# A change to a kernel

A Trainium2 kernel in raw Bass. Each change is traced through the code before it is run; then its result is given, and at the end why.

## The inputs

From the reference program:

~~~python
kernel_name = 'mk_cond_seq_d4_seqx_r4_36b2bd'
~~~

The reference program's inputs, by name, type and shape:

~~~text
x: float32 [64, 64, 256]
cond_256: float32 [64, 64]
L0_cond_norm_w: float32 [256, 64]
L0_cond_up_w: float32 [2048, 256]
L0_cond_down_w: float32 [256, 1024]
L1_cond_attn_gamma_w: float32 [256, 64]
L1_cond_attn_beta_w: float32 [256, 64]
L1_cond_W_q: float32 [256, 256]
L1_cond_W_k: float32 [256, 256]
L1_cond_W_v: float32 [256, 256]
L1_cond_W_o: float32 [256, 256]
L1_cond_attn_alpha_w: float32 [256, 64]
L1_cond_ffn_gamma_w: float32 [256, 64]
L1_cond_ffn_beta_w: float32 [256, 64]
L1_cond_gate_w: float32 [1024, 256]
L1_cond_hidden_w: float32 [1024, 256]
L1_cond_out_w: float32 [256, 1024]
L1_cond_out_b: float32 [256]
L1_cond_ffn_alpha_w: float32 [256, 64]
L2_cond_weight: float32 [256]
L2_cond_bias: float32 [256]
L2_cond_lin_w: float32 [256, 64]
L2_cond_lin_b: float32 [256]
L3_cond_Wd: float32 [128, 256]
L3_cond_bd: float32 [128]
L3_cond_Wu: float32 [256, 128]
L3_cond_bu: float32 [256]
L3_cond_Wdd: float32 [32768, 64]
L3_cond_bdd: float32 [32768]
L3_cond_Wdu: float32 [32768, 64]
L3_cond_bdu: float32 [32768]
~~~

## The kernel

This version passes the check below. Parts that the changes do not touch are left out, as marked.

~~~python
from contextlib import ExitStack
import numpy as np
import concourse.bass as bass
from concourse import mybir
F32 = mybir.dt.float32
F32R = mybir.dt.float32r
BF16 = mybir.dt.bfloat16
I32 = mybir.dt.int32
ALU = mybir.AluOpType
ACT = mybir.ActivationFunctionType
AX = mybir.AxisListType
P = 128
NB, L, D = 64, 64, 256
C = 64
FF = 1024
BN = 128
DC = D // P
FC = FF // P
TILES = NB * L // P
# ... lines 20 to 23 left out
SCORE_SCALE = (16 / 256) ** 0.5
C_NORM, C_AG, C_AB, C_AA, C_FG, C_FB, C_FA, C_LIN = range(8)
def wait(eng, sem, value):
    if isinstance(value, int) and value <= 0:
        return
    eng.wait_ge(sem, value)
def exists(index, count):
    return not isinstance(index, int) or 0 <= index < count
def at(index, size=1):
    if isinstance(index, int):
        return slice(index, index + size)
# ... lines 35 to 43 stand in the diff
    for n in range(blocks - peeled, blocks + after):
        body(n, n % 2)
def three_pass(tensor, out, stationary, moving, start, stop):
    (s_hi, s_lo), (m_hi, m_lo) = stationary, moving
    tensor.matmul(out, s_hi, m_hi, start=start, stop=False)
    tensor.matmul(out, s_hi, m_lo, start=False, stop=False)
    return tensor.matmul(out, s_lo, m_hi, start=False, stop=stop)
def build(nc, x, cond_t, cond_w, vectors, masks, w_up, w_down, w_attn, w_ffn, w_hyper, w_base, out):
    scratch = nc.dram_tensor("adapter_weights", (P, HYPER), F32, kind="Internal").ap()
    x_tiles = x.rearrange("(i p) d -> p i d", p=P)
    out_tiles = out.rearrange("(i p) d -> p i d", p=P)
    with ExitStack() as whole:
        def sem(name):
            return whole.enter_context(nc.semaphore(name))
        def sbuf(stack, name, shape, dtype=F32):
            return stack.enter_context(nc.sbuf_tensor(name, shape, dtype))
        def psum(stack, name, shape, dtype=F32):
            return stack.enter_context(nc.psum_tensor(name, shape, dtype))
        X = sbuf(whole, "X", [P, TILES, D])
        ident = sbuf(whole, "ident", [P, P])
        vec = sbuf(whole, "vec", [P, 11])
        out_b, l2_w, l2_b, lin_b, b_up = (vec[:, 2 * i:2 * i + 2] for i in range(5))
        b_down = vec[:, 10:11]
        mask = sbuf(whole, "mask", [P, 2])
        CT = sbuf(whole, "CT", [P, 8, DC, NB])
        l2_w2 = sbuf(whole, "l2_w2", [P, DC])
        sumsq = sbuf(whole, "sumsq", [P, TILES])
        rstd = sbuf(whole, "rstd", [P, TILES])
        mean = sbuf(whole, "mean", [P, TILES])
        var = sbuf(whole, "var", [P, TILES])
        newton = sbuf(whole, "newton", [P, 3, TILES])
        stats = sbuf(whole, "stats", [P, TILES, 6])
        base = sbuf(whole, "base", [P, 2, D])
        w_scale = sbuf(whole, "w_scale", [P, 1])
        warm = sbuf(whole, "warm", [P, 1])
        neg_magic = sbuf(whole, "neg_magic", [P, 1])
        wb_hi = sbuf(whole, "wb_hi", [P, 4, 2, D], F32R)
        wb_lo = sbuf(whole, "wb_lo", [P, 4, 2, D], F32R)
        rsqrt_step = sem("rsqrt_step")
        rsqrt_count = [0]
        def rsqrt_all(dve, source, scale, eps):
            half_i, nh, y = newton[:, 0].bitcast(I32), newton[:, 1], newton[:, 2]
            t = newton[:, 0]
            def step(ins):
                rsqrt_count[0] += 1
                ins.then_inc(rsqrt_step, 1)
                dve.wait_ge(rsqrt_step, rsqrt_count[0])
            step(dve.tensor_scalar(y, source, scale, eps, ALU.mult, ALU.add))
            step(dve.tensor_scalar(half_i, y.bitcast(I32), 1, None, ALU.logical_shift_right))
            step(dve.tensor_scalar(nh, y, -0.5, None, ALU.mult))
            step(dve.tensor_scalar(y.bitcast(I32), half_i, -1.0, RSQRT_SEED, ALU.mult, ALU.add))
            for i in range(3):
                step(dve.tensor_tensor(t, y, y, ALU.mult))
                step(dve.tensor_tensor(t, t, nh, ALU.mult))
                step(dve.scalar_tensor_tensor(out=(rstd[:, :] if i == 2 else y), in0=t, scalar=1.5, in1=y,
                                              op0=ALU.add, op1=ALU.mult))
        scope_a = ExitStack()
        wa_hi = sbuf(scope_a, "wa_hi", [P, DC, 2 * FF], F32R)
        wa_lo = sbuf(scope_a, "wa_lo", [P, DC, 2 * FF], F32R)
# ... lines 103 to 123 stand in the diff
        s_zero, s_ident, s_ones, s_step = sem("s_zero"), sem("s_ident"), sem("s_ones"), sem("s_step")
# ... lines 125 to 142 stand in the diff
                pool.memset(ident[:, :], 0.0).then_inc(s_ident, 1)
                pool.memset(ones[:, :], 1.0).then_inc(s_ones, 1)
                pool.memset(neg_magic[:, :], -MAGIC).then_inc(s_ones, 1)
# ... lines 146 to 181 stand in the diff
                                        cond_in[:, :], start=True, stop=True)
                ins.then_inc(s_ct, 1)
                pe.wait_ge(s_ones, 2)
                pe.wait_ge(s_abs, 1)
# ... lines 186 to 192 stand in the diff
                    dve.wait_ge(s_step, steps[0])
                dve.wait_ge(down_ld, 16)
                dve.tensor_reduce(abs_sum[:, :], down_in[:, :], AX.X, ALU.add,
                                  apply_absolute_value=True).then_inc(s_abs, 1)
                dve.wait_ge(s_wsum, 1)
                step(dve.tensor_scalar(w_scale[:, :], mean_ps[:, 0:1], 1.0 / (D * FF), 1e-5, ALU.mult, ALU.max))
                step(dve.reciprocal(w_rec[:, :], w_scale[:, :]))
# ... lines 200 to 229 stand in the diff
            h = sbuf(s, "a_h", [P, DC, 512])
            h_hi = sbuf(s, "a_h_hi", [P, 2, DC, 512], F32R)
            h_lo = sbuf(s, "a_h_lo", [P, 2, DC, 512], F32R)
            gelu = sbuf(s, "a_gelu", [P, 2, 512])
            prod = sbuf(s, "a_prod", [P, 2, FF])
            quant = sbuf(s, "a_quant", [P, 2, FF])
            q_t = sbuf(s, "a_q_t", [P, 2, FC, P], BF16)
            absmax = sbuf(s, "a_absmax", [P, 2])
            q_step = sbuf(s, "a_q_step", [P, 2])
            q_inv = sbuf(s, "a_q_inv", [P, 2])
            y_scale = sbuf(s, "a_y_scale", [P, 4])
# ... lines 241 to 249 left out
            xn_ready, norm_turned, h_made, hi_made, lo_made = (
                sem("a_xn_ready"), sem("a_norm_turned"), sem("a_h_made"), sem("a_hi_made"), sem("a_lo_made"))
            up_done, gelu_done, prod_done, absmax_done, small_done, quant_done = (
                sem("a_up_done"), sem("a_gelu_done"), sem("a_prod_done"), sem("a_absmax_done"),
                sem("a_small_done"), sem("a_quant_done"))
            q_turned, qt_made, down_done, resid_done, sq_done = (
                sem("a_q_turned"), sem("a_qt_made"), sem("a_down_done"), sem("a_resid_done"), sem("a_sq_done"))
            hy_ld = [sem(f"a_hy_ld{i}") for i in range(2)]
            hy_st = [sem(f"a_hy_st{i}") for i in range(2)]
            hy_hi_made, hy_lo_made, hy_done, hy_ev_act, hy_ev_dve = (
                sem("a_hy_hi_made"), sem("a_hy_lo_made"), sem("a_hy_done"), sem("a_hy_ev_act"), sem("a_hy_ev_dve"))
            BLOCKS = TILES // 4
# ... lines 262 to 267 stand in the diff
                    def body(n, odd):
                        for t in range(4):
                            T = n * 4 + t
                            if exists(T, TILES):
                                load(T, t % 2)
                            if exists(T - 3, TILES):
                                wait(sp, hy_ev_act, T - 2)
                                wait(sp, hy_ev_dve, T - 2)
                                sp.dma_start(scratch[:, at((T - 3) * 1024, 1024)],
                                             hy_out[:, (t + 1) % 2]).then_inc(hy_st[(t + 1) % 2], 16)
                    pipeline(sp, 0, BLOCKS, 1, body)
                    for i in range(2):
                        sp.wait_ge(hy_st[i], 16 * TILES // 2)
                @block.gpsimd
                def _(pool):
                    def body(n, odd):
                        for t in range(4):
                            T = n * 4 + t
                            if exists(T, TILES):
                                pool.wait_ge(hy_hi_made, T + 1)
                                wait(pool, hy_done, 2 * (T - 1))
                                pool.tensor_tensor(hy_lo[:, t % 2], hy_in[:, t % 2], hy_hi[:, t % 2].bitcast(F32),
                                                   ALU.subtract).then_inc(hy_lo_made, 1)
                            if t == 2 and exists(n + 1, BLOCKS):
# ... lines 292 to 301 stand in the diff
                            if exists(T - 2, TILES):
                                wait(act, q_turned, T - 1)
                                wait(act, down_done, T - 3)
                                act.activation(q_t[:, t % 2], tr_ps[:, :, :].rearrange("p a (b c) -> p (a b) c", c=P),
                                               ACT.Identity, bias=neg_magic[:, 0:1]).then_inc(qt_made, 1)
                            if exists(T, TILES):
                                act.wait_ge(up_done, 2 * T + 1)
                                wait(act, prod_done, 2 * T - 1)
                                act.activation(gelu[:, 0], u_ps[:, 1], ACT.Gelu).then_inc(gelu_done, 1)
                                act.wait_ge(hy_ld[t % 2], (n * 2 + t // 2 + 1) * 16)
                                wait(act, hy_done, 2 * (T - 1))
                                wait(act, hy_lo_made, T - 1)
                                act.activation(hy_hi[:, t % 2], hy_in[:, t % 2], ACT.Identity).then_inc(hy_hi_made, 1)
                                act.wait_ge(up_done, 2 * T + 2)
                                wait(act, prod_done, 2 * T)
                                act.activation(gelu[:, 1], u_ps[:, 3], ACT.Gelu).then_inc(gelu_done, 1)
                            if exists(T - 1, TILES):
                                act.wait_ge(hy_done, 2 * (T - 1) + 1)
                                if exists(T - 3, TILES):
                                    act.wait_ge(hy_st[(t + 1) % 2], ((n * 4 + t - 1 - (t + 1) % 2) // 2 if isinstance(n, int)
                                                                     else n * 2 + (t - 1 - (t + 1) % 2) // 2) * 16)
                                act.activation(hy_out[:, (t + 1) % 2, 0:512], hy_ps[:, :], ACT.Copy,
                                               scale=0.1).then_inc(hy_ev_act, 1)
                            if t == 2 and exists(n + 1, BLOCKS):
                                wait(act, h_made, n + 2)
                                wait(act, up_done, 8 * n)
                                wait(act, lo_made, n)
                                act.activation(h_hi[:, 1 - odd], h[:, :, :], ACT.Identity).then_inc(hi_made, 1)
                            if exists(T - 3, TILES):
                                wait(act, resid_done, T - 2)
# ... lines 332 to 338 stand in the diff
                        for t in range(4):
                            T = n * 4 + t
                            if t == 0 and exists(n + 1, BLOCKS):
                                wait(dve, norm_turned, n + 1)
                                for i in range(4):
                                    tile = (n + 1) * 4 + i
                                    ins = dve.tensor_scalar(xn[:, i], X[:, at(tile)], rstd[:, at(tile)], None, ALU.mult)
                                ins.then_inc(xn_ready, 1)
                            if exists(T, TILES):
                                dve.wait_ge(gelu_done, 2 * T + 1)
                                wait(dve, quant_done, T - 1)
                                dve.tensor_tensor(prod[:, t % 2, 0:512], u_ps[:, 0], gelu[:, 0], ALU.mult).then_inc(prod_done, 1)
                            if t == 1 and exists(n + 1, BLOCKS):
                                dve.wait_ge(norm_turned, n + 2)
                                wait(dve, lo_made, n + 1)
                                for c in range(DC):
                                    ins = dve.tensor_tensor(
                                        h[:, c].rearrange("p (b l) -> p b l", l=L),
                                        tr_ps[:, c].rearrange("p (b l) -> p b l", l=L),
                                        CT[:, C_NORM, c, at((n + 1) * 8, 8)].unsqueeze(2).to_broadcast([P, 8, L]), ALU.mult)
                                ins.then_inc(h_made, 1)
                            if exists(T - 2, TILES):
                                wait(dve, down_done, T - 1)
                                dve.scalar_tensor_tensor(out=X[:, at(T - 2)], in0=y_ps[:, 0:D].unsqueeze(1),
                                                         scalar=y_scale[:, (t + 2) % 4:(t + 2) % 4 + 1], in1=X[:, at(T - 2)],
                                                         op0=ALU.mult, op1=ALU.add).then_inc(resid_done, 1)
                            if exists(T, TILES):
                                dve.wait_ge(gelu_done, 2 * T + 2)
                                dve.tensor_tensor(prod[:, t % 2, 512:FF], u_ps[:, 2], gelu[:, 1], ALU.mult).then_inc(prod_done, 1)
                                dve.wait_ge(prod_done, 2 * T + 2)
                                dve.tensor_reduce(absmax[:, t % 2:t % 2 + 1], prod[:, t % 2], AX.X, ALU.max,
                                                  apply_absolute_value=True).then_inc(absmax_done, 1)
                            if exists(T - 1, TILES):
                                dve.wait_ge(hy_done, 2 * (T - 1) + 2)
                                if exists(T - 3, TILES):
                                    dve.wait_ge(hy_st[(t + 1) % 2], ((n * 4 + t - 1 - (t + 1) % 2) // 2 if isinstance(n, int)
                                                                     else n * 2 + (t - 1 - (t + 1) % 2) // 2) * 16)
                                dve.tensor_scalar(hy_out[:, (t + 1) % 2, 512:1024], hy_ps[:, :], 0.1, None,
                                                  ALU.mult).then_inc(hy_ev_dve, 1)
                            if exists(T, TILES):
                                r = t % 2
                                dve.wait_ge(absmax_done, T + 1)
                                dve.tensor_scalar(q_step[:, r:r + 1], absmax[:, r:r + 1], 1e-5, 1.0 / 127.0,
                                                  ALU.max, ALU.mult).then_inc(small_done, 1)
                                dve.wait_ge(small_done, 2 * T + 1)
                                dve.reciprocal(q_inv[:, r:r + 1], q_step[:, r:r + 1]).then_inc(small_done, 1)
                                dve.tensor_tensor(y_scale[:, t:t + 1], q_step[:, r:r + 1], w_scale[:, :], ALU.mult)
                                dve.wait_ge(small_done, 2 * T + 2)
# ... lines 387 to 393 stand in the diff
                        wait(pe, prod_done, 2 * T - 1 + half)
                        if t == 0 and half == 0:
                            wait(pe, hi_made, n + 1)
                            wait(pe, lo_made, n + 1)
                        tok = slice(t * P, (t + 1) * P)
                        for which in range(2):
                            cols = slice(which * FF + half * 512, which * FF + half * 512 + 512)
                            for c in range(DC):
                                ins = three_pass(pe, u_ps[:, 2 * half + which],
                                                 (h_hi[:, odd, c, tok], h_lo[:, odd, c, tok]),
                                                 (wa_hi[:, c, cols], wa_lo[:, c, cols]), c == 0, c == DC - 1)
                        ins.then_inc(up_done, 1)
                    def hyper(T, t, half):
# ... lines 407 to 411 left out
                        cols = slice(half * 512, half * 512 + 512)
                        three_pass(pe, hy_ps[:, :], (hc_hi[:, :], hc_lo[:, :]),
                                   (hy_hi[:, t % 2, cols], hy_lo[:, t % 2, cols]), True, True).then_inc(hy_done, 1)
                    def body(n, odd):
                        for t in range(4):
                            T = n * 4 + t
                            if exists(T, TILES):
                                up(T, n, odd, t, 0)
                            if exists(T - 2, TILES):
# ... lines 421 to 432 left out
                            if exists(T - 1, TILES):
                                hyper(T - 1, t + 1, 0)
                            if exists(T, TILES):
                                up(T, n, odd, t, 1)
                            if exists(T - 1, TILES):
# ... lines 438 to 446 left out
                    pipeline(pe, 1, BLOCKS, 1, body)
        scope_a.close()
        if DEBUG == "A":
            return return_after_a(nc, X, out_tiles, whole)
        scope_bc = ExitStack()
        wc_hi = sbuf(scope_bc, "wc_hi", [P, 6 * FF], F32R)
        wc_lo = sbuf(scope_bc, "wc_lo", [P, 6 * FF], F32R)
        with ExitStack() as s:
            TOK = 256
            SEQ = TOK // L
            BLOCKS = NB // SEQ
# ... lines 458 to 479 left out
            PIECE = 6 * FF // BLOCKS
# ... lines 481 to 487 left out
            O_SUMS = slice(0, 4 * 34)
            xn_ready, norm_turned, hg_made, h_made, hi_made, lo_made = (
                sem("b_xn_ready"), sem("b_norm_turned"), sem("b_hg_made"), sem("b_h_made"), sem("b_hi_made"), sem("b_lo_made"))
            q_done, k_done, v_done = sem("b_q_done"), sem("b_k_done"), sem("b_v_done")
            q_hi_made, q_lo_made, k_hi_made, k_lo_made = sem("b_q_hi_made"), sem("b_q_lo_made"), sem("b_k_hi_made"), sem("b_k_lo_made")
            v_made = sem("b_v_made")
            km_in = [sem(f"b_km_in{i}") for i in range(2)]
            KM = 8 * 16
            score_done, max_done, shift_done, exp_done = sem("b_score_done"), sem("b_max_done"), sem("b_shift_done"), sem("b_exp_done")
            p_turned, pt_made, pv_done, recip_done, on_made = (
                sem("b_p_turned"), sem("b_pt_made"), sem("b_pv_done"), sem("b_recip_done"), sem("b_on_made"))
            o_turned, o_hi_made, o_lo_made = sem("b_o_turned"), sem("b_o_hi_made"), sem("b_o_lo_made")
            proj_done, yt_made, y_turned, resid_done, sq_done = (
                sem("b_proj_done"), sem("b_yt_made"), sem("b_y_turned"), sem("b_resid_done"), sem("b_sq_done"))
            v_init, wc_made_hi, wc_made_lo = sem("b_v_init"), sem("b_wc_hi"), sem("b_wc_lo")
            wc_ld = [sem(f"b_wc_ld{i}") for i in range(2)]
            v_in = [sem(f"b_v_in{i}") for i in range(2)]
            VM = 4 * 16
            with nc.Block() as block:
                @block.sync
                def _(sp):
                    sp.wait_ge(v_init, 5)
                    def body(n, odd):
                        nxt = 1 - odd
                        if exists(n, BLOCKS):
                            wait(sp, wc_made_lo, n - 1)
                            sp.dma_start(wc_in[:, odd], w_ffn[:, at(n * PIECE, PIECE)]).then_inc(wc_ld[odd], 16)
                        if exists(n + 1, BLOCKS):
                            for part, made, masked in ((k_hi, k_hi_made, km_hi), (k_lo, k_lo_made, km_lo)):
                                wait(sp, made, n + 2)
                                for j in range(4):
                                    rows = slice(32 * j, 32 * (j + 1))
                                    sp.dma_start(masked[rows, nxt, j].rearrange("p a b -> p (a b)").bitcast(F32),
                                                 part[rows, :, :].rearrange("p a b -> p (a b)").bitcast(F32)).then_inc(km_in[nxt], 16)
                            wait(sp, v_made, n + 2)
                            for half in range(2):
                                for j in range(2):
                                    sp.dma_start(v_bd[j * L:(j + 1) * L, nxt, half:SEQ:2, j, 0:16].rearrange("p i a b -> p i (a b)"),
                                                 v_raw[half * L:(half + 1) * L, :, j * P:(j + 1) * P]).then_inc(v_in[nxt], 16)
                    pipeline(sp, 1, BLOCKS, 0, body)
                @block.gpsimd
                def _(pool):
# ... lines 530 to 536 left out
                    def body(n, odd):
                        if exists(n + 2, BLOCKS):
# ... lines 539 to 541 left out
                            pool.tensor_tensor(h4, h4, CT[:, C_AB, :, seqs].unsqueeze(3).to_broadcast([P, DC, SEQ, L]),
                                               ALU.add).then_inc(h_made, 1)
                            wait(pool, hi_made, n + 3)
                            pool.tensor_tensor(h_lo[:, odd], h[:, :, :], h_hi[:, odd].bitcast(F32),
                                               ALU.subtract).then_inc(lo_made, 1)
                        if exists(n, BLOCKS):
                            wait(pool, wc_made_hi, n + 1)
                            pool.tensor_tensor(wc_lo[:, at(n * PIECE, PIECE)], wc_in[:, odd],
                                               wc_hi[:, at(n * PIECE, PIECE)].bitcast(F32), ALU.subtract).then_inc(wc_made_lo, 1)
                    pipeline(pool, 2, BLOCKS, 0, body)
                @block.scalar
                def _(act):
                    act.activation(warm[:, :], ident[:, 0:1], ACT.Exp)
                    def body(n, odd):
                        nxt = 1 - odd
                        for b in range(SEQ):
                            B = n * SEQ + b
                            if exists(B - 4, NB):
# ... lines 560 to 562 left out
                                act.activation(o_hi[:, nxt, :, b * L:(b + 1) * L], ot_ps[:, 0:P].rearrange("p (a l) -> p a l", l=L),
                                               ACT.Identity).then_inc(o_hi_made, 1)
                            if exists(B - 1, NB):
                                wait(act, p_turned, B)
                                wait(act, pv_done, B - 2)
                                act.activation(prob_t[:, (b + 1) % 2].rearrange("p a b -> p (a b)"), pt_ps[:, :],
                                               ACT.Identity).then_inc(pt_made, 1)
                            if exists(B, NB):
# ... lines 571 to 574 left out
                            if b == 3 and exists(n + 3, BLOCKS):
# ... lines 576 to 578 left out
                                for i in range(2):
                                    tile = (n + 3) * 2 + i
                                    ins = act.activation(xn[:, i:i + 1], X[:, at(tile)], ACT.Identity, scale=rstd[:, at(tile)])
                                ins.then_inc(xn_ready, 1)
                            if b == 0 and exists(n + 1, BLOCKS):
                                wait(act, k_done, n + 2)
                                wait(act, km_in[odd], of_parity(n, odd) * KM)
                                act.activation(k_hi[:, :, :].rearrange("p a b -> p (a b)"), g_ps[1][:, :], ACT.Identity).then_inc(k_hi_made, 1)
# ... lines 587 to 593 left out
                            if b == 2 and exists(n + 2, BLOCKS):
# ... lines 595 to 597 left out
                                act.activation(h_hi[:, odd], h[:, :, :], ACT.Identity).then_inc(hi_made, 1)
                            if b == 2 and exists(n + 1, BLOCKS):
                                wait(act, v_done, n + 2)
                                wait(act, v_in[odd], of_parity(n, odd) * VM)
                                act.activation(v_raw[:, :, :].rearrange("p a b -> p (a b)"), g_ps[1][:, :], ACT.Identity).then_inc(v_made, 1)
                            if b == 3 and exists(n - 2, BLOCKS):
                                wait(act, resid_done, n - 1)
                                wait(act, sq_done, n - 2)
                                for i in range(2):
                                    ins = act.activation(sq[:, i], X[:, at((n - 2) * 2 + i)], ACT.Square,
                                                         accum_out=sumsq[:, at((n - 2) * 2 + i)])
                                ins.then_inc(sq_done, 1)
                            if b == 3 and exists(n, BLOCKS):
                                wait(act, wc_ld[odd], of_parity(n, odd) * 16)
                                act.activation(wc_hi[:, at(n * PIECE, PIECE)], wc_in[:, odd], ACT.Identity).then_inc(wc_made_hi, 1)
                    pipeline(act, 3, BLOCKS, 2, body, peeled=4)
                @block.vector
                def _(dve):
                    def body(n, odd):
                        nxt = 1 - odd
                        for b in range(SEQ):
                            B = n * SEQ + b
                            if b == 1 and exists(n + 2, BLOCKS):
                                wait(dve, norm_turned, n + 3)
                                wait(dve, lo_made, n + 2)
                                dve.tensor_tensor(h[:, :, :].rearrange("p c (b l) -> p c b l", l=L),
                                                  tr_ps[:, :].rearrange("p (c b l) -> p c b l", c=DC, l=L),
                                                  CT[:, C_AG, :, at((n + 2) * SEQ, SEQ)].unsqueeze(3).to_broadcast([P, DC, SEQ, L]),
                                                  ALU.mult).then_inc(hg_made, 1)
                            if exists(B, NB):
# ... lines 628 to 630 left out
                                dve.tensor_reduce(s_max[:, b % 2], scores, AX.X, ALU.max).then_inc(max_done, 1)
                            if exists(B - 4, NB):
                                wait(dve, o_hi_made, B - 3)
                                dve.tensor_tensor(o_lo[:, nxt, :, b * L:(b + 1) * L], ot_ps[:, 0:P].rearrange("p (a l) -> p a l", l=L),
                                                  o_hi[:, nxt, :, b * L:(b + 1) * L].bitcast(F32), ALU.subtract).then_inc(o_lo_made, 1)
                            if exists(B, NB):
                                wait(dve, exp_done, B - 1)
                                wait(dve, max_done, B + 1)
                                dve.tensor_tensor(shifted[:, b % 2], scores, s_max[:, b % 2].unsqueeze(2).to_broadcast([P, 8, L]),
                                                  ALU.subtract).then_inc(shift_done, 1)
                            if b == 1 and exists(n + 1, BLOCKS):
                                wait(dve, k_hi_made, n + 2)
                                wait(dve, km_in[odd], of_parity(n, odd) * KM)
                                dve.tensor_tensor(k_lo[:, :, :].rearrange("p a b -> p (a b)"), g_ps[1][:, :],
                                                  k_hi[:, :, :].rearrange("p a b -> p (a b)").bitcast(F32), ALU.subtract).then_inc(k_lo_made, 1)
                            if b >= 2 and exists(n + 1, BLOCKS):
                                half = b - 2
                                wait(dve, q_hi_made, n + 2)
                                dve.scalar_tensor_tensor(out=q_lo[:, nxt, :, half], in0=g_ps[0][:, :].rearrange("p (a t) -> p a t", t=L),
                                                         scalar=mask[:, half:half + 1], in1=q_hi[:, nxt, :, half].bitcast(F32),
                                                         op0=ALU.mult, op1=ALU.subtract).then_inc(q_lo_made, 1)
# ... lines 652 to 656 left out
                            if b == 0 and exists(n - 2, BLOCKS):
                                wait(dve, proj_done, n - 1)
                                wait(dve, y_turned, n - 2)
                                dve.tensor_tensor(y_t[:, :, :].rearrange("p c (b l) -> p c b l", l=L),
                                                  tr_ps[:, :].rearrange("p (c b l) -> p c b l", c=DC, l=L),
                                                  CT[:, C_AA, :, at((n - 2) * SEQ, SEQ)].unsqueeze(3).to_broadcast([P, DC, SEQ, L]),
                                                  ALU.mult).then_inc(yt_made, 1)
                            if exists(B - 2, NB):
                                wait(dve, o_turned, B - 3)
                                wait(dve, recip_done, B - 1)
                                dve.tensor_tensor(o_norm[:, b % 2], sums[:, :, 0:16],
                                                  recip[:, b % 2].unsqueeze(2).to_broadcast([P, 8, 16]), ALU.mult).then_inc(on_made, 1)
                            if b == 2 and exists(n - 2, BLOCKS):
                                wait(dve, y_turned, n - 1)
                                xs = X[:, at((n - 2) * 2, 2)]
                                dve.tensor_tensor(xs, tr_ps[:, :].rearrange("p (i d) -> p i d", d=D), xs, ALU.add).then_inc(resid_done, 1)
# ... lines 673 to 770 left out
        with ExitStack() as s:
# ... lines 772 to 787 left out
            xn_ready, norm_turned, hg_made, h_made, hi_made, lo_made = (
                sem("c_xn_ready"), sem("c_norm_turned"), sem("c_hg_made"), sem("c_h_made"), sem("c_hi_made"), sem("c_lo_made"))
            up_done, silu_done, prod_done, act_hi_made, act_lo_made, down_done = (
                sem("c_up_done"), sem("c_silu_done"), sem("c_prod_done"), sem("c_act_hi_made"), sem("c_act_lo_made"), sem("c_down_done"))
            yt_made, y_turned, resid_done = sem("c_yt_made"), sem("c_y_turned"), sem("c_resid_done")
            with nc.Block() as block:
                @block.gpsimd
                def _(pool):
                    def body(n, odd):
                        if exists(n + 1, BLOCKS):
                            wait(pool, hi_made, n + 2)
                            pool.tensor_tensor(h_lo[:, 1 - odd], h[:, :, :], h_hi[:, 1 - odd].bitcast(F32),
                                               ALU.subtract).then_inc(lo_made, 1)
                    pipeline(pool, 1, BLOCKS, 0, body)
                @block.scalar
                def _(act):
                    act.activation(warm[:, :], ident[:, 0:1], ACT.Silu)
                    def body(n, odd):
                        for m in range(FC):
# ... lines 807 to 811 left out
                            if exists(M - 1, STEPS):
                                wait(act, prod_done, M)
                                wait(act, down_done, M - 4)
                                act.activation(act_hi[:, (m + 3) % 4], act_f[:, (m + 1) % 2], ACT.Identity).then_inc(act_hi_made, 1)
                            if m == 3 and exists(n + 1, BLOCKS):
# ... lines 817 to 819 left out
                                act.activation(h_hi[:, 1 - odd], h[:, :, :], ACT.Identity).then_inc(hi_made, 1)
                    pipeline(act, 1, BLOCKS, 1, body)
                @block.vector
                def _(dve):
                    rsqrt_all(dve, sumsq[:, :], 1.0 / D, 1e-6)
                    def body(n, odd):
                        for m in range(FC):
                            M = n * FC + m
                            if exists(M, STEPS):
# ... lines 829 to 831 left out
                                dve.tensor_tensor(act_f[:, m % 2], u_ps[:, 2 * (m % 2) + 1], silu[:, m % 2], ALU.mult).then_inc(prod_done, 1)
                            if exists(M - 1, STEPS):
                                wait(dve, act_hi_made, M)
                                dve.tensor_tensor(act_lo[:, (m + 3) % 4], act_f[:, (m + 1) % 2], act_hi[:, (m + 3) % 4].bitcast(F32),
                                                  ALU.subtract).then_inc(act_lo_made, 1)
# ... lines 837 to 842 left out
                            if m == 2 and exists(n + 1, BLOCKS):
# ... lines 844 to 847 left out
                                dve.tensor_tensor(h4, tr_ps[:, :, :].rearrange("p c (b l) -> p c b l", l=L),
                                                  CT[:, C_FG, :, seqs].unsqueeze(3).to_broadcast([P, DC, SEQ, L]), ALU.mult).then_inc(hg_made, 1)
                                wait(dve, hg_made, n + 2)
                                dve.tensor_tensor(h4, h4, CT[:, C_FB, :, seqs].unsqueeze(3).to_broadcast([P, DC, SEQ, L]),
                                                  ALU.add).then_inc(h_made, 1)
# ... lines 853 to 861 left out
                            if m == 4 and exists(n - 1, BLOCKS):
                                wait(dve, y_turned, n)
                                xs = X[:, at((n - 1) * 4, 4)]
                                dve.tensor_tensor(xs, tr_ps[:, :, :].rearrange("p a (i d) -> p (a i) d", d=D), xs, ALU.add).then_inc(resid_done, 1)
# ... lines 866 to 872 left out
                def _(pe):
                    def body(n, odd):
                        for m in range(FC):
                            M = n * FC + m
                            cols = slice(m * P, (m + 1) * P)
# ... lines 878 to 916 left out
        with ExitStack() as s:
# ... lines 918 to 931 left out
            w_ld = [sem(f"d_w_ld{i}") for i in range(2)]
            stored = [sem(f"d_stored{i}") for i in range(2)]
            stat_step, wd_made, wu_made = sem("d_stat_step"), sem("d_wd_made"), sem("d_wu_made")
            xn_ready, norm_turned, xt_made, down_done, relu_done, up_done, yt_made, y_turned, res_made = (
                sem("d_xn_ready"), sem("d_norm_turned"), sem("d_xt_made"), sem("d_down_done"), sem("d_relu_done"),
                sem("d_up_done"), sem("d_yt_made"), sem("d_y_turned"), sem("d_res_made"))
            with nc.Block() as block:
                @block.sync
                def _(sp):
                    def body(n, odd):
                        if exists(n, BLOCKS):
                            wait(sp, down_done, n - 1)
# ... lines 944 to 946 left out
                            wait(sp, up_done, n - 1)
                            sp.dma_start(wu[:, odd], scratch[at(NB + n * SEQ, SEQ), :].rearrange("b (p f) -> p b f", p=P)).then_inc(w_ld[odd], 16)
                        if exists(n - 2, BLOCKS):
                            wait(sp, res_made, n - 1)
                            sp.dma_start(out_tiles[:, at((n - 2) * 4, 4), :], result[:, odd]).then_inc(stored[odd], 16)
                    pipeline(sp, 0, BLOCKS, 2, body)
                    for i in range(2):
                        sp.wait_ge(stored[i], 16 * BLOCKS // 2)
                LOADS = (SEQ + 1) * 16
                @block.gpsimd
                def _(pool):
                    def body(n, odd):
                        if exists(n, BLOCKS):
                            wait(pool, w_ld[odd], ((n - odd) // 2 + 1 if isinstance(n, int) else (n - odd) // 2 + 1) * LOADS)
                            pool.tensor_tensor(wu[:, odd], wu[:, odd], base[:, 1].unsqueeze(1).to_broadcast([P, SEQ, D]),
                                               ALU.add).then_inc(wu_made, 1)
# ... lines 963 to 978 left out
                def _(dve):
                    steps = [0]
                    def step(ins):
                        steps[0] += 1
                        ins.then_inc(stat_step, 1)
                        dve.wait_ge(stat_step, steps[0])
# ... lines 985 to 992 left out
                    def body(n, odd):
                        if exists(n + 1, BLOCKS):
# ... lines 995 to 1002 left out
                            dve.tensor_tensor(wd[:, nxt], wd[:, nxt], base[:, 0].unsqueeze(1).to_broadcast([P, SEQ, D]),
                                              ALU.add).then_inc(wd_made, 1)
# ... lines 1005 to 1060 left out
def return_after_a(nc, X, out_tiles, whole):
    done = whole.enter_context(nc.semaphore("dbg_done"))
    with nc.Block() as block:
        @block.sync
        def _(sp):
            sp.dma_start(out_tiles, X[:, :, :]).then_inc(done, 16)
            sp.wait_ge(done, 16)
def kernel(**inputs):
# ... lines 1069 to 1073 left out
    cond_w = np.concatenate([i["L0_cond_norm_w"], i["L1_cond_attn_gamma_w"], i["L1_cond_attn_beta_w"],
                             i["L1_cond_attn_alpha_w"], i["L1_cond_ffn_gamma_w"], i["L1_cond_ffn_beta_w"],
                             i["L1_cond_ffn_alpha_w"], i["L2_cond_lin_w"]]).T
    vectors = np.concatenate([i["L1_cond_out_b"].reshape(DC, P), i["L2_cond_weight"].reshape(DC, P),
# ... lines 1078 to 1080 left out
    masks = np.stack([(row % 32 // 16 == half) * SCORE_SCALE for half in range(2)], 1).astype(np.float32)
# ... lines 1082 to 1084 left out
    w_attn = np.stack([chunked(w) for w in (wq, wk, wv)] + [wo], 1)
# ... lines 1086 to 1089 left out
    w_base = np.stack([chunked(i["L3_cond_Wd"].T).reshape(P, D), chunked(i["L3_cond_bdd"].reshape(BN, D).T).reshape(P, D),
# ... lines 1091 to 1103 left out
~~~

## The check

Each version is built for the chip and then run in the instruction-level simulator with its race detector on. The run must end, and the outputs must be finite and agree with the reference within bounds. A version can fail by a data race, a semaphore race, a deadlock, NaN or inf, wrong values, a read of memory that it has not written, or a refusal by the build. The simulator fills memory that was never written with NaN and refuses most reads of bytes that still belong to an earlier tile.

## Change 1, to the kernel above

~~~diff
--- before.py
+++ after.py
@@ -35,9 +35,11 @@
     return bass.ds(index, size)
 def of_parity(n, odd):
     return (n - odd) // 2 + 1
-def pipeline(eng, before, blocks, after, body, peeled=2):
+def pipeline(eng, before, blocks, after, body, peeled=2, once=None):
     for n in range(-before, 2):
         body(n, n % 2)
+    if once:
+        once()
     with eng.Fori(1, (blocks - peeled) // 2) as pair:
         for odd in range(2):
             body(pair * 2 + odd, odd)
@@ -103,21 +105,22 @@
         wd_q = sbuf(scope_a, "wd_q", [P, FC, D], BF16)
         hc_hi = sbuf(scope_a, "hc_hi", [P, P], F32R)
         hc_lo = sbuf(scope_a, "hc_lo", [P, P], F32R)
+        attn_in = sbuf(scope_a, "attn_in", [P, 4 * 2 * D])
+        base_in = sbuf(scope_a, "base_in", [P, 4, D])
         setup = ExitStack()
         up_in = sbuf(setup, "up_in", [P, DC, 2 * FF])
         down_in = sbuf(setup, "down_in", [P, FC * D])
-        attn_in = sbuf(setup, "attn_in", [P, 4 * 2 * D])
         cond_in = sbuf(setup, "cond_in", [C, NB])
         cond2 = sbuf(setup, "cond2", [P, P])
         condw_in = sbuf(setup, "condw_in", [C, 8 * D])
-        base_in = sbuf(setup, "base_in", [P, 4, D])
-        square = sbuf(setup, "square", [P, 2, D])
+        square_a = sbuf(setup, "square_a", [P, 4, D])
+        square_v = sbuf(setup, "square_v", [P, 4, D])
         ones = sbuf(setup, "ones", [P, P])
         abs_sum = sbuf(setup, "abs_sum", [P, 1])
         w_rec = sbuf(setup, "w_rec", [P, 1])
         ct_ps = psum(setup, "ct_ps", [P, 8, DC, NB])
         mean_ps = psum(setup, "mean_ps", [P, 512])
-        small_in, cond2_in, base_ld = sem("small_in"), sem("cond2_in"), sem("base_ld")
+        small_in, vec_in, cond2_in, base_ld = sem("small_in"), sem("vec_in"), sem("cond2_in"), sem("base_ld")
         x_in = [sem(f"x_in{i}") for i in range(4)]
         up_ld = [sem(f"up_ld{i}") for i in range(4)]
         down_ld, attn_ld = sem("down_ld"), sem("attn_ld")
@@ -125,18 +128,21 @@
         s_ct, s_abs, s_wsum, s_sq, s_sqd, s_hi, s_tanh = (
             sem("s_ct"), sem("s_abs"), sem("s_wsum"), sem("s_sq"), sem("s_sqd"), sem("s_hi"), sem("s_tanh"))
         XG = TILES // 4
+        table_steps = [0]
+        wb_made = sem("wb_made")
         with nc.Block() as block:
             @block.sync
             def _(sp):
-                for src, dst in ((cond_t, cond_in), (cond_w, condw_in), (vectors, vec), (masks, mask)):
-                    sp.dma_start(dst[:, :], src).then_inc(small_in, 16)
+                sp.dma_start(cond_in[:, :], cond_t).then_inc(small_in, 16)
+                sp.dma_start(condw_in[:, :], cond_w).then_inc(small_in, 16)
+                sp.wait_ge(s_zero, 1)
+                for h in range(2):
+                    sp.dma_start(cond2[h * C:(h + 1) * C, h * NB:(h + 1) * NB], cond_t).then_inc(cond2_in, 16)
+                for src, dst in ((vectors, vec), (masks, mask)):
+                    sp.dma_start(dst[:, :], src).then_inc(vec_in, 16)
                 for g in range(4):
                     cols = slice(g * FF // 2, (g + 1) * FF // 2)
                     sp.dma_start(up_in[:, :, cols], w_up[:, :, cols]).then_inc(up_ld[g], 16)
-                sp.wait_ge(s_zero, 1)
-                for h in range(2):
-                    sp.dma_start(cond2[h * C:(h + 1) * C, h * NB:(h + 1) * NB], cond_t).then_inc(cond2_in, 16)
-                sp.dma_start(base_in[:, :, :], w_base).then_inc(base_ld, 16)
             @block.gpsimd
             def _(pool):
                 pool.memset(cond2[:, :], 0.0).then_inc(s_zero, 1)
@@ -146,36 +152,38 @@
                 pool.wait_ge(s_ident, 1)
                 pool.affine_select(out=ident[:, :], in_=ident[:, :], compare_op=ALU.not_equal, fill=1.0,
                                    base=0, pattern=[[-1, P]], channel_multiplier=1).then_inc(s_ident, 1)
-                pool.wait_ge(s_hi, 6)
-                pool.tensor_tensor(wb_lo[:, :, :, :].rearrange("p a b c -> p (a b c)"), attn_in[:, :],
-                                   wb_hi[:, :, :, :].rearrange("p a b c -> p (a b c)").bitcast(F32), ALU.subtract)
+                pool.wait_ge(s_hi, 1)
+                pool.tensor_tensor(hc_lo[:, :], cond2[:, :], hc_hi[:, :].bitcast(F32), ALU.subtract)
+                for g in range(4):
+                    cols = slice(g * FF // 2, (g + 1) * FF // 2)
+                    pool.wait_ge(s_hi, g + 2)
+                    pool.tensor_tensor(wa_lo[:, :, cols], up_in[:, :, cols], wa_hi[:, :, cols].bitcast(F32), ALU.subtract)
             @block.scalar
             def _(act):
                 act.dma_start(down_in[:, :], w_down).then_inc(down_ld, 16)
                 for g in range(4):
                     act.dma_start(X[:, g * XG:(g + 1) * XG, :], x_tiles[:, g * XG:(g + 1) * XG, :]).then_inc(x_in[g], 16)
-                act.dma_start(attn_in[:, :], w_attn).then_inc(attn_ld, 16)
                 act.wait_ge(cond2_in, 32)
                 act.activation(hc_hi[:, :], cond2[:, :], ACT.Identity).then_inc(s_hi, 1)
                 for g in range(4):
+                    for i in range(g * XG // 2, (g + 1) * XG // 2):
+                        act.wait_ge(x_in[g], 16)
+                        if i >= 4:
+                            act.wait_ge(s_sq, i - 3)
+                        act.activation(square_a[:, i % 4], X[:, 2 * i], ACT.Square,
+                                       accum_out=sumsq[:, 2 * i:2 * i + 1]).then_inc(s_sq, 1)
                     cols = slice(g * FF // 2, (g + 1) * FF // 2)
                     act.wait_ge(up_ld[g], 16)
                     act.activation(wa_hi[:, :, cols], up_in[:, :, cols], ACT.Identity).then_inc(s_hi, 1)
+                act.wait_ge(vec_in, 32)
                 act.wait_ge(s_ct, 1)
                 for c in range(DC):
                     act.activation(CT[:, C_LIN, c], ct_ps[:, C_LIN, c], ACT.Tanh, bias=lin_b[:, c:c + 1]).then_inc(s_tanh, 1)
-                for i in range(TILES // 2):
-                    act.wait_ge(x_in[2 * i // XG], 16)
-                    if i:
-                        act.wait_ge(s_sq, i)
-                    act.activation(square[:, 0], X[:, 2 * i], ACT.Square,
-                                   accum_out=sumsq[:, 2 * i:2 * i + 1]).then_inc(s_sq, 1)
-                act.wait_ge(attn_ld, 16)
-                act.activation(wb_hi[:, :, :, :].rearrange("p a b c -> p (a b c)"), attn_in[:, :],
-                               ACT.Identity).then_inc(s_hi, 1)
+                act.wait_ge(s_ones, 2)
+                act.activation(warm[:, :], neg_magic[:, :], ACT.Gelu)
             @block.tensor
             def _(pe):
-                pe.wait_ge(small_in, 64)
+                pe.wait_ge(small_in, 32)
                 for i in range(8):
                     for c in range(DC):
                         ins = pe.matmul(ct_ps[:, i, c], condw_in[:, i * D + c * P:i * D + (c + 1) * P],
@@ -186,7 +194,7 @@
                 pe.matmul(mean_ps[:, 0:1], ones[:, :], abs_sum[:, :], start=True, stop=True).then_inc(s_wsum, 1)
             @block.vector
             def _(dve):
-                steps = [0]
+                steps = table_steps
                 def step(ins):
                     steps[0] += 1
                     ins.then_inc(s_step, 1)
@@ -200,30 +208,19 @@
                 step(dve.tensor_scalar(down_in[:, :], down_in[:, :], w_rec[:, 0:1], MAGIC, ALU.mult, ALU.add))
                 step(dve.tensor_scalar(down_in[:, :], down_in[:, :], MAGIC, 1.0, ALU.subtract, ALU.min))
                 step(dve.tensor_scalar(wd_q[:, :, :].rearrange("p a b -> p (a b)"), down_in[:, :], -1.0, None, ALU.max))
-                dve.wait_ge(s_hi, 1)
-                step(dve.tensor_tensor(hc_lo[:, :], cond2[:, :], hc_hi[:, :].bitcast(F32), ALU.subtract))
-                for g in range(4):
-                    cols = slice(g * FF // 2, (g + 1) * FF // 2)
-                    dve.wait_ge(s_hi, g + 2)
-                    step(dve.tensor_tensor(wa_lo[:, :, cols], up_in[:, :, cols], wa_hi[:, :, cols].bitcast(F32), ALU.subtract))
+                for i in range(TILES // 2):
+                    dve.wait_ge(x_in[(2 * i + 1) // XG], 16)
+                    if i >= 4:
+                        dve.wait_ge(s_sqd, i - 3)
+                    dve.tensor_tensor_reduce(out=square_v[:, i % 4], in0=X[:, 2 * i + 1], in1=X[:, 2 * i + 1], scale=1.0,
+                                             scalar=0.0, op0=ALU.mult, op1=ALU.add,
+                                             accum_out=sumsq[:, 2 * i + 1:2 * i + 2]).then_inc(s_sqd, 1)
+                dve.wait_ge(s_sqd, TILES // 2)
+                dve.wait_ge(s_sq, TILES // 2)
+                rsqrt_all(dve, sumsq[:, :], 1.0 / D, 1e-6)
                 dve.wait_ge(s_tanh, 2)
                 step(dve.tensor_copy(CT[:, 0:C_LIN], ct_ps[:, 0:C_LIN]))
                 step(dve.tensor_scalar(CT[:, C_NORM], CT[:, C_NORM], 1.0, None, ALU.add))
-                for c in range(DC):
-                    step(dve.tensor_scalar(CT[:, C_LIN, c], CT[:, C_LIN, c], l2_b[:, c:c + 1], l2_w[:, c:c + 1], ALU.add, ALU.mult))
-                    step(dve.tensor_scalar(CT[:, C_LIN, c], CT[:, C_LIN, c], l2_b[:, c:c + 1], None, ALU.add))
-                step(dve.tensor_tensor(l2_w2[:, :], l2_w, l2_w, ALU.mult))
-                dve.wait_ge(base_ld, 16)
-                for i in range(2):
-                    step(dve.scalar_tensor_tensor(out=base[:, i], in0=base_in[:, 2 * i + 1], scalar=0.1,
-                                                  in1=base_in[:, 2 * i], op0=ALU.mult, op1=ALU.add))
-                for i in range(TILES // 2):
-                    dve.wait_ge(x_in[(2 * i + 1) // XG], 16)
-                    step(dve.tensor_tensor_reduce(out=square[:, 1], in0=X[:, 2 * i + 1], in1=X[:, 2 * i + 1], scale=1.0,
-                                                  scalar=0.0, op0=ALU.mult, op1=ALU.add,
-                                                  accum_out=sumsq[:, 2 * i + 1:2 * i + 2]))
-                dve.wait_ge(s_sq, TILES // 2)
-                rsqrt_all(dve, sumsq[:, :], 1.0 / D, 1e-6)
         setup.close()
         with ExitStack() as s:
             xn = sbuf(s, "a_xn", [P, 4, D])
@@ -262,6 +259,8 @@
             with nc.Block() as block:
                 @block.sync
                 def _(sp):
+                    sp.dma_start(attn_in[:, :], w_attn).then_inc(attn_ld, 16)
+                    sp.dma_start(base_in[:, :, :], w_base).then_inc(base_ld, 16)
                     def load(T, r):
                         wait(sp, hy_lo_made, T - 1)
                         sp.dma_start(hy_in[:, r], w_hyper[:, at(T * 1024, 1024)]).then_inc(hy_ld[r], 16)
@@ -292,10 +291,14 @@
                                 wait(pool, hi_made, n + 2)
                                 pool.tensor_tensor(h_lo[:, 1 - odd], h[:, :, :], h_hi[:, 1 - odd].bitcast(F32),
                                                    ALU.subtract).then_inc(lo_made, 1)
-                    pipeline(pool, 1, BLOCKS, 0, body)
+                    def split_attention_weights():
+                        pool.wait_ge(wb_made, 1)
+                        for i in range(4):
+                            pool.tensor_tensor(wb_lo[:, i].rearrange("p b c -> p (b c)"), attn_in[:, i * DC * D:(i + 1) * DC * D],
+                                               wb_hi[:, i].rearrange("p b c -> p (b c)").bitcast(F32), ALU.subtract)
+                    pipeline(pool, 1, BLOCKS, 0, body, once=split_attention_weights)
                 @block.scalar
                 def _(act):
-                    act.activation(warm[:, :], neg_magic[:, :], ACT.Gelu)
                     def body(n, odd):
                         for t in range(4):
                             T = n * 4 + t
@@ -332,7 +335,11 @@
                                 wait(act, sq_done, T - 4)
                                 act.activation(sq[:, (t + 1) % 2], X[:, at(T - 3)], ACT.Square,
                                                accum_out=sumsq[:, at(T - 3)]).then_inc(sq_done, 1)
-                    pipeline(act, 1, BLOCKS, 1, body)
+                    def split_attention_weights():
+                        act.wait_ge(attn_ld, 16)
+                        act.activation(wb_hi[:, :, :, :].rearrange("p a b c -> p (a b c)"), attn_in[:, :],
+                                       ACT.Identity).then_inc(wb_made, 1)
+                    pipeline(act, 1, BLOCKS, 1, body, once=split_attention_weights)
                 @block.vector
                 def _(dve):
                     def body(n, odd):
@@ -387,7 +394,20 @@
                                 wait(dve, q_turned, T - 1)
                                 dve.tensor_scalar(quant[:, r], prod[:, r], q_inv[:, r:r + 1], MAGIC,
                                                   ALU.mult, ALU.add).then_inc(quant_done, 1)
-                    pipeline(dve, 1, BLOCKS, 1, body)
+                    def finish_tables():
+                        def step(ins):
+                            table_steps[0] += 1
+                            ins.then_inc(s_step, 1)
+                            dve.wait_ge(s_step, table_steps[0])
+                        for c in range(DC):
+                            step(dve.tensor_scalar(CT[:, C_LIN, c], CT[:, C_LIN, c], l2_b[:, c:c + 1], l2_w[:, c:c + 1], ALU.add, ALU.mult))
+                            step(dve.tensor_scalar(CT[:, C_LIN, c], CT[:, C_LIN, c], l2_b[:, c:c + 1], None, ALU.add))
+                        step(dve.tensor_tensor(l2_w2[:, :], l2_w, l2_w, ALU.mult))
+                        dve.wait_ge(base_ld, 16)
+                        for i in range(2):
+                            step(dve.scalar_tensor_tensor(out=base[:, i], in0=base_in[:, 2 * i + 1], scalar=0.1,
+                                                          in1=base_in[:, 2 * i], op0=ALU.mult, op1=ALU.add))
+                    pipeline(dve, 1, BLOCKS, 1, body, once=finish_tables)
                 @block.tensor
                 def _(pe):
                     def up(T, n, odd, t, half):
~~~

### Trace

1. Hunks in order.
 - `pipeline` gains `once`, called after the peeled head and before `Fori`.
 - `attn_in` and `base_in` move from `setup` to `scope_a`; `square` becomes `square_a` and `square_v`, four slots each; `vec_in`, `wb_made` and `table_steps` are new.
 - Setup sync: `small_in` covers two loads, `vec_in` two; cond2 loads go ahead of up loads; the base load leaves.
 - Setup Pool: `hc_lo` and `wa_lo` replace `wb_lo`.
 - Setup Act: squares interleave with `wa_hi`; the attention load and `wb_hi` leave; the Gelu warm-up arrives.
 - Setup PE: waits for 32, not 64.
 - Setup DVE: loses `hc_lo`, `wa_lo`, C_LIN, `l2_w2` and `base`; squares and rsqrt come earlier.
 - Phase A: sync loads `attn_in` and `base_in`; Pool, Act and DVE get one `once` function each.

2. Space. Phase A grows by `attn_in` 4*2*256*4 = 8192 bytes and `base_in` 4096 bytes. The `whole` buffers come to about 57 KiB (X 32, wb 16, CT 4, base 2, the rest small). `scope_a` is 32 + 4 + 1 + 12 = 49 KiB. Printed phase A buffers: h 4, h_hi 8, h_lo 8, gelu 4, prod 8, quant 8, q_t 4, xn 4. Four hyper buffers of two 1024-float slots add 32, and sq about 2. That is about 82 KiB, so near 188 KiB against about 208 usable. Some declarations are left out (241 to 249), but the shapes used imply these sizes. Setup needs about 57 + 49 + 42 KiB. Both fit.

3. Setup small loads. PE reads `condw_in` and `cond_in`, the two destinations that raise `small_in`; 32 is their full sum, so both have landed. `vec` and `mask` raise `vec_in` to 32. Act runs `act.wait_ge(vec_in, 32)` before `bias=lin_b[:, c:c + 1]`. Later users of `vec` and `mask` stand in later blocks, behind Act having passed that wait. No partial DMA count is waited on anywhere here.

4. `cond2`. Pool memsets it and raises `s_zero`; sync waits for 1, then issues both quadrant loads. Act waits for `cond2_in` 32, writes `hc_hi`, and raises `s_hi` to 1. Pool waits for `s_hi` 1 before reading `cond2` and `hc_hi` for `hc_lo`. The chain memset, loads, hi, lo is complete. Does sync's new wait ahead of the up loads close a cycle? The memset is Pool's first instruction and waits for nothing, so no.

5. `wa_lo` on Pool. Act's `s_hi` values are 1 for hc and 2, 3, 4, 5 for g = 0..3. Pool waits for g + 2: 2, 3, 4, 5. Each group's `up_in` columns were awaited by Act through `up_ld[g]` at 16. All operands are SBUF, so the Trainium skill's ban on GpSimd touching PSUM is respected. The old wait for 6 is gone along with the sixth increment. Each `wa_lo` write covers separate columns and no Pool instruction reads another's output. The consumer is PE in the next Block; the exit of the setup `nc.Block()` stands between, and setup buffers are released only after it.

6. Act squares. XG = 8. For g = 0, i = 0..3, X tiles 0, 2, 4, 6, `x_in[0]`. For g = 1, i = 4 waits for `s_sq` 1, so square 0, the previous owner of slot 0, is finished. A middle trip, i = 9, waits for 6, which covers square 5 in slot 1. Last, i = 15 waits for 12, covering square 11 in slot 3. The Trainium skill states that the ScalarE queue is strict FIFO, and the increments come from that engine only, so the counts identify those squares. Outputs go to separate `sumsq` columns.

7. DVE squares. i = 0..15 read odd tiles 1..31 with `x_in[(2*i+1)//8]`; i = 4 waits for `s_sqd` 1, i = 15 for 12. Then `s_sqd` 16 and `s_sq` 16 precede `rsqrt_all`, which reads all 32 columns. `s_sqd` existed already and is raised only here in the printed setup. The scratch is now separate per engine.

8. Does DVE still see completed PSUM before the CT copy? `dve.wait_ge(s_tanh, 2)` follows Act's tanh pair, which follows `s_ct`, PE's last CT matmul. So PE writes and Act reads of `ct_ps` are over. `mean_ps` is 2 KiB beside `ct_ps` at 4 KiB, so it has its own bank. The C_NORM addition is behind the copy's `step`.

9. Gelu warm-up. `neg_magic` is Pool's second `s_ones` increment; Act waits for 2 before reading it. Moving it out of phase A removes no initialisation, since the memset is still in setup.

10. Could setup deadlock? Act needs only DMAs, Pool's memsets, `s_ct` and its own `s_sq`. PE needs `small_in`, `s_ones` and `s_abs`; DVE raises `s_abs` after `down_ld`, before any wait on Act. Pool needs Act's `s_hi`. DVE needs Act's `s_sq` and `s_tanh`. There is no edge from Act back to DVE's late work, so the graph has no cycle.

11. `attn_in` in phase A. Sync's DMA raises `attn_ld`; Act's `once` waits for 16, writes `wb_hi` and raises `wb_made`; Pool waits for 1. Pool piece i takes columns i*512 to (i+1)*512; i = 0 is 0:512 and i = 3 is 1536:2048, matching `wb_lo[:, i]` of 2 by 256. The destination is allocated in `scope_a`, separate from both setup's reused space and phase A buffers, and lives until `scope_a.close()`.

12. Does Pool stopping for `wb_made` form a cycle with Act? Before `once`, both trace n = -1, 0, 1. Act at n = 1, T = 7 needs `hy_lo_made` 6 and, at t = 2, `lo_made` 1 and `h_made` 3. Pool's bodies through n = 1 supply `hy_lo_made` 8 and `lo_made` 3 before its wait. Pool's own needs there, `hy_hi_made` 8 and `hi_made` 3, are issued by Act before Act's `once`. Act therefore reaches `once` without Pool's later work. The other engines pause at most until it finishes.

13. `finish_tables`. `table_steps` is the same list the setup DVE used, so the `s_step` numbers continue rather than restarting. Each C_LIN operation waits for its predecessor. `base_ld` 16 guards both `base` results. Tanh output and `vec` belong to the finished setup Block. Printed phase A reads of CT use C_NORM, a disjoint slice. `base` has printed readers only in phase D. `once` is called outside `Fori`, so its fixed waits and increments are emitted once.

14. Weighing: no open race, cycle, stale slot or unwritten read follows from the printed lines, and arithmetic is unchanged apart from placement. The riskiest new access is Pool's phase A read of `attn_in` and `wb_hi`; `pool.wait_ge(wb_made, 1)`, behind Act's `attn_ld` wait, closes it. The forecast is a pass; the remaining doubt rests on left-out phase A declarations.

Verdict before the run: it passes the check (chance of passing: 89 in 100).

### Result

The version passed the check.

## Why change 1 passed

A near version failed with a data race:

~~~text
RaceCondition: Single-core race (core 0)
READ(neg_magic) without proper synchronization with prior op WRITE(neg_magic) which is Pool instruction #8, but this READ is only synchronized with Pool instructions through #5.
Prior Instruction I-68 :  PL Memset out=[dt.float32@neg_magic_set:[[1, 128], [1, 1]]] mode=Const constant=3409969152  update:S[s_ones]++1
Current Instruction I-148 : ACT Activation out=[dt.float32@warm_set:[[1, 128], [1, 1]]] in=[dt.float32@neg_magic_set:[[1, 128], [1, 1]], 0, 1, 0] func=ActivationFunctionType.Gelu 
~~~

From that version to this one:

~~~diff
--- before.py
+++ after.py
@@ -180,4 +180,5 @@
                 for c in range(DC):
                     act.activation(CT[:, C_LIN, c], ct_ps[:, C_LIN, c], ACT.Tanh, bias=lin_b[:, c:c + 1]).then_inc(s_tanh, 1)
+                act.wait_ge(s_ones, 2)
                 act.activation(warm[:, :], neg_magic[:, :], ACT.Gelu)
             @block.tensor
~~~

The tightest place is the Gelu warm-up, moved from phase A into the setup Block, where Pool is still writing its constants. `act.activation(warm[:, :], neg_magic[:, :], ACT.Gelu)` reads what `pool.memset(neg_magic[:, :], -MAGIC).then_inc(s_ones, 1)` writes. The line just before the activation, `act.wait_ge(s_ones, 2)`, orders them: the two memsets of `ones` and `neg_magic` each add 1, so 2 means both are complete. In the kernel before the change, the activation stood in the next `nc.Block()`, so the end of the setup Block came between.

The near version lacks only that wait. Its message names the pair: the `neg_magic` memset, Pool instruction #8, and the Act Gelu, I-148, synchronized with Pool only through #5. The other Act waits do not reach the memset: PE raises `s_ct` before its own `pe.wait_ge(s_ones, 2)`, and `cond2_in` likely supplies only the earlier order, through `s_zero`.

The deciding rule comes from the message: a read needs an ordering with the prior write. The Trainium skill agrees that engines run in parallel and synchronize only through semaphores.

On a chip. No chip run of this version is shown, and a pass in the simulator leaves that open.

The trace in hindsight. Step 9 decided the near version's difference: "Act waits for 2 before reading it". One phrase is false: step 5's "no Pool instruction reads another's output". `hc_lo` reads zeros that Pool's memset left in `cond2`, and `affine_select` reads Pool's `ident`; the `s_hi` chain of step 4 and `pool.wait_ge(s_ident, 1)` order them. Step 12 leaves out Pool's `hy_done` wait of 12 at T = 7; Act waits for the same count in that trip. Step 2 inferred the hyper-buffer sizes from the shapes used, since their declarations are left out; the pass settles the fit and the absence of a simulator deadlock. Step 14 named `attn_in` and `wb_hi` as riskiest, which hold too.

To carry over. When an instruction moves from a later Block into the Block that initialises its operand, check that its engine waits on the initialising instruction's semaphore at a count that includes that increment, or is otherwise ordered after it, as `cond2_in` orders Act after the `cond2` memset through `s_zero`.
